# Layer 1: one tile in every second round gathered by the sync engine instead of by the gather queue

A Trainium2 kernel in raw Bass, reviewed for correctness before it was run.

## The reference

~~~python
import numpy as np
import jax
import jax.numpy as jnp
def _softmax(x, axis=-1):
    return jax.nn.softmax(x, axis=axis)
def _gelu(x):
    return jax.nn.gelu(x, approximate=True)
def _silu(x):
    return jax.nn.silu(x)
def _sigmoid(x):
    return jax.nn.sigmoid(x)
def _layernorm(x, axis=-1, eps=1e-05):
    m = jnp.mean(x, axis=axis, keepdims=True)
    v = jnp.var(x, axis=axis, keepdims=True)
    return (x - m) / jnp.sqrt(v + eps)
def _scatter_add(tgt, idx, src, axis=0):
    return tgt.at[idx].add(src)
def _segment_sum(src, seg, n):
    return jax.ops.segment_sum(src, seg, n)
kernel_name = 'mk_gnn_resnorm_d2_gnn_r8_6564ee'
def setup_inputs(seed: int=0):
    np.random.seed(seed)
    _w = jnp.asarray
    def _rec_inputs():
        import jax
        import jax.numpy as jnp
        _gk = jax.random.key(seed)
        x = -0.000202 + 1 * jax.random.normal(jax.random.fold_in(_gk, 1), (12500, 256), jnp.float32)
        src = jax.random.randint(jax.random.fold_in(_gk, 2), (200000,), 0, 12500, jnp.int32)
        dst = jax.random.randint(jax.random.fold_in(_gk, 3), (200000,), 0, 12500, jnp.int32)
        _o = jnp.argsort(dst, stable=True)
        src = src[_o]
        dst = dst[_o]
        return (x, src, dst)
    x, src, dst = _rec_inputs()
    def _L0_gnn_setup():
        import jax, jax.numpy as jnp
        import numpy as np
        N_NODES = 3125
        N_EDGES = 50000
        D = 256
        key = jax.random.key(seed)
        k1, k2, k3, k4, k5 = jax.random.split(key, 5)
        feat = jax.random.normal(k1, (N_NODES, D), dtype=jnp.float32)
        src = jax.random.randint(k2, (N_EDGES,), 0, N_NODES, dtype=jnp.int32)
        dst = jax.random.randint(k3, (N_EDGES,), 0, N_NODES, dtype=jnp.int32)
        a = float(np.sqrt(6.0 / (D + D)))
        W1 = jax.random.uniform(k4, (D, D), minval=-a, maxval=a, dtype=jnp.float32)
        W2 = jax.random.uniform(k5, (D, D), minval=-a, maxval=a, dtype=jnp.float32)
        b = jnp.zeros((D,), dtype=jnp.float32)
        return {'feat': feat, 'W1': W1, 'W2': W2, 'b': b, 'src': src, 'dst': dst}
    _L0_gnn_all = _L0_gnn_setup()
    _L0_gnn_in = {k: v for k, v in _L0_gnn_all.items() if k in ('W1', 'W2', 'b')}
    del _L0_gnn_all
    def _L1_gnn_setup():
        import jax, jax.numpy as jnp
        import numpy as np
        N_NODES = 12500
        N_EDGES = 200000
        IN_DIM = 256
        OUT_DIM = 256
        key = jax.random.key(seed)
        k1, k2, k3 = jax.random.split(key, 3)
        x = jax.random.normal(k1, (N_NODES, IN_DIM), dtype=jnp.float32)
        limit = 0.1 * np.sqrt(6.0 / (IN_DIM + OUT_DIM))
        W = jax.random.uniform(k2, (OUT_DIM, IN_DIM), dtype=jnp.float32, minval=-limit, maxval=limit)
        b = jnp.zeros((OUT_DIM,), dtype=jnp.float32)
        edge_index = jax.random.randint(k3, (2, N_EDGES), 0, N_NODES, dtype=jnp.int64)
        return {'x': x, 'W': W, 'b': b, 'edge_index': edge_index}
    _L1_gnn_all = _L1_gnn_setup()
    _L1_gnn_in = {k: v for k, v in _L1_gnn_all.items() if k in ('W', 'b')}
    del _L1_gnn_all
    return {'x': x, 'src': src, 'dst': dst, 'L0_gnn_W1': _L0_gnn_in['W1'], 'L0_gnn_W2': _L0_gnn_in['W2'], 'L0_gnn_b': _L0_gnn_in['b'], 'L1_gnn_W': _L1_gnn_in['W'], 'L1_gnn_b': _L1_gnn_in['b']}
def reference(x, src, dst, L0_gnn_W1, L0_gnn_W2, L0_gnn_b, L1_gnn_W, L1_gnn_b):
    import jax
    import jax.numpy as jnp
    def _L0_gnn_ref(feat, W1, W2, b, src, dst):
        import jax, jax.numpy as jnp
        import numpy as np
        N_NODES = 3125
        N_EDGES = 50000
        D = 256
        n = feat.shape[0]
        ones = jnp.ones(src.shape[0], dtype=feat.dtype)
        out_deg = jnp.maximum(jax.ops.segment_sum(ones, src, num_segments=n), 1.0)
        in_cnt = jax.ops.segment_sum(ones, dst, num_segments=n)
        t1 = feat @ W1
        msg = t1[src] + feat[src] * feat[dst] @ W2
        scale = jnp.sqrt(out_deg[src]) * jnp.sqrt(out_deg[dst])
        msg = msg / scale[:, None]
        agg = jax.ops.segment_sum(msg, dst, num_segments=n)
        embed = jnp.where(in_cnt[:, None] > 0, t1 + agg, jnp.zeros_like(t1))
        embed = embed + b
        embed = jax.nn.leaky_relu(embed, negative_slope=0.01)
        norm = jnp.linalg.norm(embed, axis=1, keepdims=True)
        embed = embed / jnp.maximum(norm, 1e-12)
        return embed
    def _L1_gnn_ref(x, W, b, edge_index):
        import jax, jax.numpy as jnp
        import numpy as np
        N_NODES = 12500
        N_EDGES = 200000
        IN_DIM = 256
        OUT_DIM = 256
        num_nodes = x.shape[0]
        src, tgt = (edge_index[0], edge_index[1])
        xt = jnp.einsum('ni,oi->no', x, W) + b
        out = jax.ops.segment_sum(xt[src], tgt, num_segments=num_nodes)
        deg = jax.ops.segment_sum(jnp.ones_like(tgt, dtype=x.dtype), tgt, num_segments=num_nodes)
        out = out / (deg + 1.0)[:, None]
        return out
    edge_index = jnp.stack([src, dst])
    x = _layernorm(x + _L0_gnn_ref(x, L0_gnn_W1, L0_gnn_W2, L0_gnn_b, src, dst), axis=-1)
    x = _layernorm(x + _L1_gnn_ref(x, L1_gnn_W, L1_gnn_b, edge_index), axis=-1)
    return x
_drawn_inputs = setup_inputs
def setup_inputs(seed=0):
    import zlib
    import numpy as np
    out = dict(_drawn_inputs(seed))
    spreads = {'L0_gnn_b': (0.0, 0.8), 'L1_gnn_b': (0.0, 0.1)}
    factors = {'L0_gnn_W2': 3.893}
    for name, (base, spread) in spreads.items():
        noise = np.random.default_rng([zlib.crc32(name.encode()), seed]).standard_normal(out[name].shape)
        drawn = base * np.exp(spread * noise) if base else spread * noise
        out[name] = jnp.asarray(drawn.astype(out[name].dtype))
    for name, factor in factors.items():
        out[name] = (out[name] * factor).astype(out[name].dtype)
    return out
~~~

## The kernel before

This version passed the check below.

Parts that the change does not touch are left out, as marked.

~~~python
import concourse.bass as bass
from concourse import mybir
from contextlib import ExitStack
F32, BF16, I32 = mybir.dt.float32, mybir.dt.bfloat16, mybir.dt.int32
ALU = mybir.AluOpType
ACT = mybir.ActivationFunctionType
AX = mybir.AxisListType
P = 128
D = 256
KF = D // P
NODES = 12500
EDGES = 200000
NW = -(-NODES // P)
NPAD = NW * P
LAST_ROWS = NODES - (NW - 1) * P
ROUNDS = NW // 2
U = 32
TILES = ROUNDS * U
GT = 8
GR = U // GT
GROUPS = TILES // GT
DW = D + 1
PITCH = 264
ACC_W = NW + 1
BLOCKS = -(-TILES // P)
FULL_TILES = EDGES // P
LAST_EDGES = EDGES - FULL_TILES * P
LAST_BLOCK_TILES = TILES - (BLOCKS - 1) * P
PAD_SRC = NPAD - 1
PAD_DST = NODES
HB = 16
SB = 7
STEP_BATCHES = 69
STEP_TILES = 480
SRC_BATCHES = (TILES - STEP_TILES) // HB
HI = NW
GPB = P // GT
LAST_K = 1
FIND_K = 0
FIND_U = 8
TURN_U = 24
LAST_TURN_U = 18
LAST_MIX_U = 20
ENDS = ROUNDS - 1
AHEAD = 3
HOTS = 4
SUMS = 4
QT = U // 4
FINAL = -(-EDGES // P) - (ROUNDS - 1) * U
X_CHUNKS = [(w, w + 7) for w in range(0, NW, 7)]
KEPT = 6
KEPT_ROUNDS = ROUNDS - 2
KEPT_TILES = KEPT * KEPT_ROUNDS
UNIT = 3
KEPT_UNITS = KEPT_TILES // UNIT
UNITS = U * PITCH // (UNIT * D)
X_EVERY = 4
BASES_AT = 78
NAT_AT = NW * D - 4 * BLOCKS * P
KE = KEPT * P
DUMP = NPAD
LOOP_FIRST, LOOP_END = 2, ROUNDS - 1
def gnn(nc, x, src, dst, w1, w2, b0, wl, b1, out):
    table = [nc.dram_tensor("scaled_x", (NPAD, D), F32, kind="Internal").ap(),
             nc.dram_tensor("x1", (NPAD, D), F32, kind="Internal").ap()]
    kept = nc.dram_tensor("kept_rows", (KEPT_ROUNDS, P, KEPT * D), F32, kind="Internal").ap()
    base_dram = nc.dram_tensor("group_bases", (BLOCKS * GPB,), I32, kind="Internal").ap()
    sums_dram = [nc.dram_tensor(f"sums{n}", (NPAD + P, DW), F32, kind="Internal").ap() for n in range(2)]
    with ExitStack() as ctx:
        def sb(name, shape, dt=F32):
            return ctx.enter_context(nc.sbuf_tensor(name, shape, dt))
        def sem(name):
            return ctx.enter_context(nc.semaphore(name))
        big = sb("big", [P, ACC_W * DW])
        acc = big[:, :].rearrange("p (w f) -> p w f", w=ACC_W)
        x_all = big[:, 0:NW * D].rearrange("p (w f) -> p w f", w=NW)
        ring = sb("ring", [P, U, PITCH])
        ring_flat = ring[:, :, :].rearrange("p u f -> p (u f)")
        early = [ring_flat[:, n * UNIT * D:(n + 1) * UNIT * D] for n in range(UNITS)]
        staging = big[:, NAT_AT:NW * D]
        nat = [staging[:, n * BLOCKS * P:(n + 1) * BLOCKS * P] for n in range(2)]
        nat_i = [staging[:, (2 + n) * BLOCKS * P:(3 + n) * BLOCKS * P].bitcast(I32) for n in range(2)]
        first_src = sb("first_src", [P, KEPT], I32)
        src_col = sb("src_col", [P, TILES + U], I32)
        dst_col = sb("dst_col", [P, TILES])
        dst_rel = sb("dst_rel", [P, TILES + AHEAD * GT])
        src_lo = sb("src_lo", [P, TILES], BF16)
        src_hi = sb("src_hi", [P, TILES], BF16)
        place_hot = dst_col[:, 0:KE]
        place_src = dst_col[:, KE:2 * KE].bitcast(I32)
        hot_space = sb("hot_space", [P, HOTS, GT, P])
        hot = hot_space[:, :, :, :].rearrange("p b t n -> p (b t n)").bitcast(BF16)[:, 0:2 * HB * (P + HI)].rearrange(
# ... lines 93 to 99 left out
        step_digits = halves[:, :, :, :].rearrange("p s h f -> p (s h f)")[:, 0:2 * STEP_TILES].rearrange(
            "p (d t) -> p d t", d=2)
        idx = sb("idx", [P, U], I32)
        ident = sb("ident", [P, P])
        lower = sb("lower", [P, P])
# ... lines 105 to 109 left out
        epsilon = sb("epsilon", [P, 1])
        bounds = sb("bounds", [P, 2, BLOCKS])
        gmin = sb("gmin", [BLOCKS, GPB])
        gmax = sb("gmax", [BLOCKS, GPB])
        floor_i = sb("floor_i", [BLOCKS, GPB], I32)
        floor_late = sb("floor_late", [BLOCKS, GPB // GR, GR - LAST_K - 1], I32)
        floor_f = sb("floor_f", [BLOCKS, GPB])
        gmin_i = sb("gmin_i", [BLOCKS, GPB], I32)
        bad = sb("bad", [BLOCKS, 4])
        flag = sb("flag", [1, 1], I32)
        base_row = sb("base_row", [1, BLOCKS * GPB], I32)
        block_row = sb("block_row", [1, BLOCKS * GPB], I32)
        base_row_f = sb("base_row_f", [1, BLOCKS * GPB])
        here_mask = sb("here_mask", [P, 2, GROUPS])
        r = sb("r", [P, NW])
        r_kept = sb("r_kept", [P, KEPT * (KEPT_ROUNDS + 1)])
        root = sb("root", [P, NW])
        columns = sb("columns", [P, P])
        w1_s = sb("w1_s", [P, KF, D])
        w2_s = sb("w2_s", [P, KF, D])
        wt_s = sb("wt_s", [P, KF, D])
        b0_s = sb("b0_s", [P, D])
        b1_s = sb("b1_s", [P, D])
        x_t = [sb(f"x_t{n}", [P, D]) for n in range(2)]
        a_t = [sb(f"a_t{n}", [P, 2, KF, P]) for n in range(2)]
        out_t = [sb(f"out_t{n}", [P, D]) for n in range(2)]
        sums_space = sb("sums_space", [P, KEPT * NW])
        sums_t = sums_space[:, 0:2 * DW].rearrange("p (s f) -> p s f", s=2)
        block_hot = sums_space[:, :].rearrange("p (b t n) -> p b t n", b=2, t=UNIT)
        x_now = [x_t[n][:, :] for n in range(2)]
        x_last = [sums_space[:, n * D:(n + 1) * D] for n in range(2)]
        mask_last = sb("mask_last", [P, 2])
        wl_s = [a_t[n][:, 0, :, :] for n in range(2)]
        e = [sb(f"e{n}", [P, D]) for n in range(2)]
        step_rows = [e[n][:, 0:HI] for n in range(2)]
        scal = sb("scal", [P, 8])
        pair = [scal[:, 2 * n:2 * n + 2] for n in range(4)]
        stats = sb("stats", [P, 2, 6])
        mv = sb("mv", [P, 2, 2])
        banks = ctx.enter_context(nc.psum_tensor("banks", [P, 8, 512], F32))
# ... lines 150 to 190 left out
        first_in = sem("first_in")
        early_in = [sem(f"early_in{n}") for n in range(UNITS)]
        kept_out = [sem(f"kept_out{n}") for n in range(UNITS)]
        kept_in = sem("kept_in")
        kept_scaled = sem("kept_scaled")
        places_in = sem("places_in")
        places_made = sem("places_made")
        places_found = sem("places_found")
        r_kept_made = sem("r_kept_made")
        ring_ones = sem("ring_ones")
        x_scaled_act = sem("x_scaled_act")
        x_scaled = sem("x_scaled")
        table_stored = [sem(f"table_stored{c}") for c in range(len(X_CHUNKS))]
        acc_zeroed_act = sem("acc_zeroed_act")
        acc_zeroed = sem("acc_zeroed")
        idx_ready = sem("idx_ready")
        rows_in = [sem(f"rows_in{u}") for u in range(U)]
        gather_turn = sem("gather_turn")
        sync_turn = sem("sync_turn")
        dst_hot_made = sem("dst_hot_made")
        groups_done = sem("groups_done")
        groups_added = sem("groups_added")
        act_turn = sem("act_turn")
        x_in = [sem(f"x_in{n}") for n in range(2)]
        sums_in = sem("sums_in")
        stored = [sem(f"stored{n}") for n in range(2)]
        out_ready = [sem(f"out_ready{n}") for n in range(2)]
        a_ready = [sem(f"a_ready{n}") for n in range(2)]
        mixed = sem("mixed")
        sums_taken = sem("sums_taken")
        halves_turned = sem("halves_turned")
        projected = sem("projected")
        square_ready = sem("square_ready")
        norm_ready = sem("norm_ready")
        var_ready = sem("var_ready")
        var_rooted = sem("var_rooted")
        table1_whole = sem("table1_whole")
# ... lines 228 to 238 left out
        block = ctx.enter_context(nc.Block())
        def group_no(layer, i, k):
            return layer * GROUPS + i * GR + k
        def node_no(layer, m):
            return layer * ROUNDS + m
        @block.sync
        def _(sp):
            for s in range(2):
                sp.sem_inc(stored[s], 16)
            sp.dma_start(first_src[:, :], src[U * P:U * P + KE].rearrange("(t p) -> p t", p=P),
                         allow_slow_non_contiguous=True).then_inc(first_in, 16)
            sp.wait_ge(edges_padded, 1)
            for n, edges in enumerate((src, dst)):
# ... lines 252 to 259 left out
            def load_x_chunk(first, end):
# ... lines 261 to 265 left out
                if end == NW:
                    sp.dma_start(x_all[0:LAST_ROWS, NW - 1, :], x[(NW - 1) * P:NODES, :]).then_inc(x_loaded, 16)
            def load_weights():
                sp.dma_start(w1_s[:, :, :], w1.rearrange("(k p) n -> p k n", p=P)).then_inc(weights_loaded, 16)
# ... lines 270 to 292 left out
            def load_x(layer, m, w, s):
                if layer == 1:
                    rows = table[1][bass.ds(w * P, P), :]
                    sp.dma_start(x_t[s][:, :], rows).then_inc(x_in[s], 16)
                elif isinstance(w, int) and w == NW - 1:
                    sp.dma_start(x_t[s][0:LAST_ROWS, :], x[w * P:NODES, :]).then_inc(x_in[s], 16)
                else:
                    sp.dma_start(x_t[s][:, :], x[bass.ds(w * P, P), :]).then_inc(x_in[s], 16)
            def store(layer, m, w, s):
                sp.wait_ge(out_ready[s], node_no(layer, m) + 1)
                if layer == 0:
                    sp.dma_start(table[1][bass.ds(w * P, P), :], out_t[s][:, :]).then_inc(stored[s], 16)
                elif isinstance(w, int) and w == NW - 1:
                    sp.dma_start(out[w * P:NODES, :], out_t[s][0:LAST_ROWS, :]).then_inc(stored[s], 16)
                else:
                    sp.dma_start(out[bass.ds(w * P, P), :], out_t[s][:, :]).then_inc(stored[s], 16)
            def load_x_last(layer):
                first = (NW - 2) * P
                rows = table[1] if layer else x
                for n in range(2):
                    sp.wait_ge(x_in[n], 16 * (node_no(layer, ENDS - 1) + 1))
                sp.dma_start(x_last[0], rows[first:first + P, :]).then_inc(x_in[0], 16)
                sp.dma_start(x_last[1][0:LAST_ROWS, :], rows[first + P:NODES, :]).then_inc(x_in[1], 16)
            def next_pair(layer, m, last=False):
                sp.wait_ge(var_ready, node_no(layer, m) + 1)
                for s in range(0 if last else 2):
                    load_x(layer, m + 1, 2 * m + 2 + s, s)
                for s in range(2):
                    store(layer, m, 2 * m + s, s)
            def layer_end(layer):
                for s in range(2):
                    sp.wait_ge(stored[s], 16 * ((layer + 1) * ROUNDS + 1))
                if layer == 0:
                    sp.sem_inc(table1_whole, 1)
            def sum_rows(layer, s, w):
                sp.dma_start(sums_t[:, s, :], sums_dram[layer][bass.ds(w * P, P), :]).then_inc(sums_in, 16)
            def load_kept(i):
                sp.wait_ge(groups_done, group_no(0, i - 1, 0) + 1)
                sp.dma_start(ring[:, 0:KEPT, 0:D], kept[bass.ds(i - 1, 1), :, :].rearrange(
                    "a p (t f) -> p (a t) f", t=KEPT)).then_inc(kept_in, 16)
            def load_places(i):
                if not (isinstance(i, int) and i == 1):
                    sp.wait_ge(places_made, i - 1)
                sp.dma_start(place_src[:, :], src[bass.ds(i * U * P, KE)].rearrange("(a n) -> a n", a=1)
                             .to_broadcast([P, KE])).then_inc(places_in, 16)
            def middle_round(layer, i, kept_ahead=False, places_ahead=False):
                if kept_ahead:
                    load_kept(i + 1)
                if places_ahead:
                    load_places(i + 2)
                next_pair(layer, i - 1)
            sp.wait_ge(flag_made, 1)
            disordered = sp.value_load(flag[0:1, 0:1], min_val=0, max_val=1)
            with sp.If(disordered == 0):
                for c in range(len(X_CHUNKS)):
                    sp.wait_ge(table_stored[c], 16)
                sp.wait_ge(ring_ones, 1)
                for layer in range(2):
                    for s in range(2):
                        load_x(layer, 0, s, s)
                    if layer == 0:
                        load_places(1)
                        load_kept(1)
                        load_places(2)
                        load_kept(2)
                        load_places(3)
                    next_pair(layer, 0)
                    with sp.Fori(LOOP_FIRST, KEPT_ROUNDS - 1) as i:
                        middle_round(layer, i, layer == 0, layer == 0)
                    middle_round(layer, KEPT_ROUNDS - 1, layer == 0)
                    middle_round(layer, KEPT_ROUNDS)
                    load_x_last(layer)
                    next_pair(layer, ROUNDS - 2, last=True)
                    for s in range(2):
                        store(layer, ROUNDS - 1, NW - 2 + s, s)
                    layer_end(layer)
            with sp.Else():
                sp.wait_ge(acc_zeroed, 1)
                for n in range(2):
                    sp.dma_start(sums_dram[n][0:NPAD, :].rearrange("(p w) f -> p (w f)", p=P),
                                 big[:, 0:NW * DW]).then_inc(sums_zeroed, 16)
                    sp.dma_start(sums_dram[n][NPAD:NPAD + P, :], zeros[:, :]).then_inc(sums_zeroed, 16)
                for layer in range(2):
                    sp.wait_ge(tile_over, (layer + 1) * TILES + 1)
                    for s in range(2):
                        load_x(layer, 0, s, s)
                    for s in range(2):
                        sum_rows(layer, s, s)
                    with sp.Fori(0, ROUNDS - 2) as m:
                        next_pair(layer, m)
                        for s in range(2):
                            sum_rows(layer, s, 2 * m + 2 + s)
                    next_pair(layer, ROUNDS - 2)
                    for s in range(2):
                        sum_rows(layer, s, NW - 2 + s)
# ... lines 388 to 391 left out
        def _(g):
            nc.gpsimd.iota(lane[:, :], pattern=[[0, 1]], base=0, channel_multiplier=1,
                           allow_small_or_imprecise_dtypes=True).then_inc(consts_made, 1)
            nc.gpsimd.iota(floor_i[:, :], pattern=[[2 * P, GPB // GR], [0, GR]], base=-2 * P,
                           channel_multiplier=2 * P * (GPB // GR)).then_inc(consts_made, 1)
            nc.gpsimd.iota(floor_late[:, :, :], pattern=[[2 * P, GPB // GR], [0, GR - LAST_K - 1]], base=0,
                           channel_multiplier=2 * P * (GPB // GR)).then_inc(consts_made, 1)
            nc.gpsimd.iota(dump_row[:, :], pattern=[[0, 1]], base=DUMP, channel_multiplier=1,
                           allow_small_or_imprecise_dtypes=True).then_inc(consts_made, 1)
            nc.gpsimd.memset(ident[:, :], 0.0).then_inc(consts_made, 1)
            nc.gpsimd.memset(lower[:, :], 1.0).then_inc(consts_made, 1)
# ... lines 403 to 405 left out
            nc.gpsimd.iota(columns[:, :], pattern=[[1, P]], base=0, channel_multiplier=0,
                           allow_small_or_imprecise_dtypes=True).then_inc(consts_made, 1)
            nc.gpsimd.memset(between[:, :], 0.0).then_inc(consts_made, 1)
            g.wait_ge(consts_made, 11)
# ... lines 410 to 413 left out
            for n, (value, offset) in enumerate(((0.25, 0), (-0.25, 1), (0.25, 1 - P))):
                g.wait_ge(consts_made, 13 + n)
                nc.gpsimd.affine_select(out=between[:, :], in_=between[:, :], compare_op=ALU.not_equal, fill=value,
                                        base=offset, pattern=[[-1, P]], channel_multiplier=1).then_inc(consts_made, 1)
            def gather_quarter(layer, i, q, end=U, first=0):
                g.wait_ge(idx_ready, (layer * ROUNDS + i) * 4 + q + 1)
                g.sem_inc(gather_turn, 1)
                for u in range(max(q * QT, first), min((q + 1) * QT, end)):
                    g.indirect_dma_start(ring[:, u, 0:D], None, table[layer],
                                         bass.IndirectOffsetOnAxis(ap=idx[:, u:u + 1], axis=0)).then_inc(rows_in[u], 16)
            def gather_kept(n):
                place, t = n // UNIT % UNITS, n % UNIT
                if t == 0 and n >= UNITS * UNIT:
                    g.wait_ge(kept_out[place], 16 * (n // (UNITS * UNIT)))
                tile = (n // KEPT + 1) * U + n % KEPT
                sources = first_src[:, n:n + 1] if n < KEPT else src_col[:, tile:tile + 1]
                g.indirect_dma_start(early[place][:, t * D:(t + 1) * D], None, x,
                                     bass.IndirectOffsetOnAxis(ap=sources, axis=0)).then_inc(early_in[place], 16)
            g.wait_ge(first_in, 16)
            for n in range(KEPT):
                gather_kept(n)
            g.wait_ge(edges_in_cols, 1)
            for n in range(KEPT, KEPT_TILES):
                gather_kept(n)
            for place in range(UNITS):
                g.wait_ge(kept_out[place], 16 * len(range(place, KEPT_UNITS, UNITS)))
            g.wait_ge(idx_ready, 4)
            for c in range(len(X_CHUNKS)):
                g.wait_ge(table_stored[c], 16)
            g.wait_ge(flag_made, 1)
            disordered = g.value_load(flag[0:1, 0:1], min_val=0, max_val=1)
            with g.If(disordered == 0):
                for layer in range(2):
                    if layer == 1:
                        g.wait_ge(table1_whole, 1)
                    for i in range(2):
                        for q in range(4):
                            gather_quarter(layer, i, q, first=KEPT if layer == 0 and i == 1 else 0)
                    with g.Fori(LOOP_FIRST, LOOP_END) as i:
                        for q in range(4):
                            gather_quarter(layer, i, q, first=0 if layer else KEPT)
                    for q in range(4):
                        gather_quarter(layer, ROUNDS - 1, q, FINAL)
            with g.Else():
                g.wait_ge(sums_zeroed, 64)
                g.sem_inc(tile_over, 1)
                for layer in range(2):
                    if layer == 1:
                        g.wait_ge(table1_whole, 1)
                    with g.Fori(0, TILES) as t:
                        g.wait_ge(one_idx_ready, layer * TILES + t + 1)
                        g.sem_inc(gather_turn, 1)
                        g.indirect_dma_start(ring[:, 0, 0:D], None, table[layer],
                                             bass.IndirectOffsetOnAxis(ap=idx[:, 0:1], axis=0)).then_inc(row_in, 16)
                        g.wait_ge(comb_ready, layer * TILES + t + 1)
                        g.sem_inc(gather_turn, 1)
                        g.indirect_dma_start(sums_dram[layer],
                                             bass.IndirectOffsetOnAxis(ap=idx[:, 1:2], axis=0), ring[:, 1, 0:DW], None,
                                             compute_op=ALU.add).then_inc(row_added, 16)
                        g.wait_ge(row_added, 16 * (layer * TILES + t + 1))
                        g.sem_inc(tile_over, 1)
        @block.scalar
        def _(act):
# ... lines 477 to 483 left out
            nc.scalar.copy(idx[:, :], src_col[:, 0:U]).then_inc(idx_ready, 4)
            def step_batch(n, half, tiles=SB):
                act.wait_ge(steps_used, n + 1)
                act.sem_inc(act_turn, 1)
# ... lines 488 to 518 left out
            def refill(layer, i, q):
                act.wait_ge(groups_done, group_no(layer, i, q) + 1)
                act.sem_inc(act_turn, 1)
                nc.scalar.copy(idx[:, q * QT:(q + 1) * QT],
                               src_col[:, bass.ds(i * U + U + q * QT, QT)]).then_inc(idx_ready, 1)
            def clear_sums(m):
                act.wait_ge(mixed, 2 * m + 2)
# ... lines 526 to 531 left out
            def take_turned(layer, m):
                parts = 2 if layer == 0 else 1
                for s in range(2):
                    act.wait_ge(halves_turned, 2 * node_no(layer, m) + s + 1)
                    if s == 0:
                        act.wait_ge(projected, 2 * node_no(layer, m) + 2)
                    act.sem_inc(act_turn, 1)
                    nc.scalar.copy(a_t[s][:, 0:parts, :, :].rearrange("p h k n -> p (h k n)"),
                                   turned[s][:, 0:parts * D]).then_inc(a_ready[s], 1)
            def roots(layer, m):
                if layer == 0:
                    act.wait_ge(square_ready, m + 1)
                    nc.scalar.activation(pair[2], pair[1], ACT.Sqrt).then_inc(norm_ready, 1)
                act.wait_ge(var_ready, node_no(layer, m) + 1)
                nc.scalar.activation(pair[3], mv[:, :, 1], ACT.Sqrt, bias=epsilon[:, 0:1]).then_inc(var_rooted, 1)
            def scale_kept(i):
# ... lines 548 to 554 left out
                last.then_inc(kept_scaled, 1)
            def round_(layer, i, sums, ended, with_kept=False, last=False):
                if with_kept:
                    scale_kept(i)
                for q in range(4):
                    if sums and q == LAST_K + 1:
                        if layer == 0 and not last:
                            clear_sums(i - 1)
                        elif layer == 1:
                            act.wait_ge(groups_added, group_no(layer, i, LAST_K + 1) + SUMS)
                            take_sums(i - 1, acc[:, bass.ds(2 * i - 2, 2), :])
                    if sums and q == (LAST_K + 1 if last else GR - 1):
# ... lines 567 to 592 left out
            with act.Else():
                for layer in range(2):
                    with act.Fori(0, TILES) as t:
                        act.wait_ge(tile_over, layer * TILES + t + 1)
                        act.sem_inc(act_turn, 1)
                        nc.scalar.copy(idx[:, 0:1], src_col[:, bass.ds(t, 1)]).then_inc(one_idx_ready, 1)
                    with act.Fori(0, ROUNDS) as m:
                        if layer == 1:
                            act.wait_ge(sums_in, 32 * (node_no(layer, m) + 1))
                            take_sums(m, sums_t)
                        take_turned(layer, m)
                        roots(layer, m)
        @block.vector
        def _(v):
            def ordered():
                v.drain()
            def hot_batch(n, batch, half):
                v.wait_ge(hot_used, n + 1)
                for digit, hots, size in ((src_lo, lo_hot, P), (src_hi, hi_hot, HI)):
# ... lines 612 to 737 left out
            for place in range(UNITS):
                v.wait_ge(kept_out[place], 16 * len(range(place, KEPT_UNITS, UNITS)))
            nc.vector.memset(ring[:, :, D:DW], 1.0).then_inc(ring_ones, 1)
            def load_block(i, k):
                return v.value_load(block_row[0:1, bass.ds(i * GR + k, 1)], min_val=0, max_val=NW - 1)
            def add_group(layer, i, k, block):
                v.wait_ge(groups_done, group_no(layer, i, k) + 1)
                for n in range(2):
                    here = big[:, bass.ds((block + n) * DW, DW)]
                    last = nc.vector.scalar_tensor_tensor(here, group_sum(k % SUMS), here_mask[:, n, bass.ds(i * GR + k, 1)],
                                                          here, ALU.mult, ALU.add)
                last.then_inc(groups_added, 1)
            def mix(m, sums, xs=x_now, mask=pair[0], last=False):
                two = bass.ds(2 * m, 2)
                nc.vector.scalar_tensor_tensor(mask, sums[:, :, D], 0.0, r[:, two], ALU.is_gt, ALU.mult)
# ... lines 753 to 761 left out
            def finish_sums(layer, m, sums, xs=x_now, mask=scal, results=project):
                for s in range(2):
                    v.wait_ge(stored[s], 16 * (node_no(layer, m) + 1))
                if layer == 0:
                    v.wait_ge(projected, 2 * m + 4)
# ... lines 767 to 779 left out
                else:
# ... lines 781 to 786 left out
                    for s in range(2):
                        v.wait_ge(x_in[s], 16 * (node_no(1, m) + 1))
                        nc.vector.scalar_tensor_tensor(e[s][:, :], b1_s[:, :], scal[:, 4 + s:5 + s], xs[s],
                                                       ALU.mult, ALU.add)
# ... lines 791 to 814 left out
            def norm(layer, m):
                v.wait_ge(var_rooted, node_no(layer, m) + 1)
                nc.vector.reciprocal(pair[3], pair[3])
                ordered()
# ... lines 819 to 821 left out
                ordered()
            def round_(layer, i, sums, ended, find=False, last=False):
                block = load_block(i, 0)
                for k in range(GR):
# ... lines 826 to 847 left out
            with v.If(disordered == 0):
                v.wait_ge(acc_zeroed_act, 1)
                ordered()
                for layer in range(2):
                    if layer == 1:
                        v.wait_ge(acc_zeroed, ROUNDS)
                    round_(layer, 0, False, False, layer == 0)
                    round_(layer, 1, True, False, layer == 0)
# ... lines 856 to 870 left out
            with v.Else():
# ... lines 872 to 874 left out
                for layer in range(2):
                    with v.Fori(0, TILES) as t:
                        n = layer * TILES + t
                        v.wait_ge(tile_over, n + 1)
                        nc.vector.tensor_copy(scal[:, 5:6], dst_col[:, bass.ds(t, 1)]).then_inc(dcol_ready, 1)
                        ordered()
                        v.wait_ge(drow_spread, n + 1)
# ... lines 882 to 898 left out
                    with v.Fori(0, ROUNDS) as m:
                        v.wait_ge(sums_in, 32 * (node_no(layer, m) + 1))
                        if layer == 0:
                            mix(m, sums_t)
# ... lines 903 to 906 left out
        def _(pe):
# ... lines 908 to 911 left out
            def turn_edges(n):
# ... lines 913 to 917 left out
                last.then_inc(edges_turned, 1)
            def hist_batch(n, half, first, last_one):
                pe.wait_ge(hot_made, n + 1)
                for t in range(HB):
                    last = nc.tensor.matmul(hist, lo_hot[half][:, t, :], hi_hot[half][:, t, :],
                                            start=first and t == 0, stop=last_one and t == HB - 1)
                last.then_inc(hot_used, 1)
            def step_batch(n, half, first, last_one, tiles=SB):
                pe.wait_ge(steps_made, n + 1)
                for t in range(tiles):
# ... lines 928 to 946 left out
            pe.wait_ge(step_diffs_made, 1)
            nc.tensor.matmul(hist, between[:, :], step_rows[1], start=False, stop=True).then_inc(counts_whole, 1)
            pe.wait_ge(bounds_read, 1)
            pe.wait_ge(weights_loaded, 96)
# ... lines 951 to 955 left out
            nc.tensor.matmul(banks[0:1, 2, 0:1], bad[:, 0:1], ones[0:BLOCKS, 0:1],
                             start=True, stop=True).then_inc(bad_summed, 1)
            pe.wait_ge(bases_float, 1)
            nc.tensor.matmul(banks[:, 7, P:P + GROUPS], ones[0:1, :], base_row_f[:, 0:GROUPS],
                             start=True, stop=True).then_inc(bases_spread, 1)
            def turn_halves(layer, m):
                for s in range(2):
# ... lines 963 to 972 left out
            def products(layer, m, results=project):
                weights = (w1_s, w2_s) if layer == 0 else (wt_s,)
                for s in range(2):
                    pe.wait_ge(a_ready[s], node_no(layer, m) + 1)
                    parts = [(a_t[s][:, h, k, :], w[:, k, :]) for h, w in enumerate(weights) for k in range(KF)]
                    for n, (left, right) in enumerate(parts):
                        last = nc.tensor.matmul(results[s], left, right, start=n == 0, stop=n == len(parts) - 1)
                    last.then_inc(projected, 1)
            def find_places(i):
                pe.wait_ge(places_made, i)
                for t in range(KEPT):
                    last = nc.tensor.matmul(found[:, t // UNIT, t % UNIT, :], place_hot[:, t * P:(t + 1) * P], r[:, :],
                                            start=True, stop=True)
                last.then_inc(places_found, 1)
            def round_(layer, i, finish, end=U, with_kept=False, find=False, last_one=False):
                for k in range(GR):
                    pe.wait_ge(dst_hot_made, group_no(layer, i, k) + 1)
                    pe.wait_ge(groups_added, group_no(layer, i, k) + 1)
                    tiles = range(k * GT, min((k + 1) * GT, end))
                    for u in tiles:
                        if with_kept and u < KEPT:
                            pe.wait_ge(kept_scaled, i)
                        elif u < KEPT:
                            rounds_before = (layer * 2 + i) if layer else (0 if isinstance(i, int) and i == 0 else 1)
                            pe.wait_ge(rows_in[u], 16 * (rounds_before + 1))
                        else:
                            rounds_before = layer * (ROUNDS if u < FINAL else ROUNDS - 1) + i
                            pe.wait_ge(rows_in[u], 16 * (rounds_before + 1))
                        last = nc.tensor.matmul(group_sum(k % SUMS), dst_hot[:, k % HOTS, u - k * GT, :], ring[:, u, 0:DW],
                                                start=u == tiles[0], stop=u == tiles[-1])
                        if u == tiles[-1]:
                            last.then_inc(groups_done, 1)
                        if find and u == FIND_U - 1:
                            find_places(i + 1)
                        if finish and u == (LAST_TURN_U if last_one else TURN_U) - 1:
                            if find:
                                pe.wait_ge(r_kept_made, i + 1)
                            turn_halves(layer, i - 1)
                        if finish and u == (LAST_MIX_U if last_one else U) - 1:
                            products(layer, i - 1)
            pe.wait_ge(r_made, 1)
            pe.wait_ge(w_copied, 1)
            pe.wait_ge(ring_ones, 1)
            pe.wait_ge(flag_made, 1)
            disordered = pe.value_load(flag[0:1, 0:1], min_val=0, max_val=1)
            with pe.If(disordered == 0):
                for layer in range(2):
                    first = layer == 0
                    round_(layer, 0, False, find=first)
                    round_(layer, 1, True, with_kept=first, find=first)
                    with pe.Fori(LOOP_FIRST, KEPT_ROUNDS) as i:
                        round_(layer, i, True, with_kept=first, find=first)
                    round_(layer, KEPT_ROUNDS, True, with_kept=first)
                    round_(layer, ROUNDS - 1, True, FINAL, last_one=True)
                    turn_halves(layer, ROUNDS - 1)
                    products(layer, ROUNDS - 1, project_last)
            with pe.Else():
                for layer in range(2):
                    with pe.Fori(0, TILES) as t:
                        n = layer * TILES + t
                        pe.wait_ge(dcol_ready, n + 1)
                        nc.tensor.matmul(banks[:, 0, 0:P], scal[:, 5:6].to_broadcast([P, P]), ident[:, :],
                                         start=True, stop=True).then_inc(drow_spread, 1)
                        pe.wait_ge(same_ready, n + 1)
                        pe.wait_ge(row_in, 16 * (n + 1))
                        nc.tensor.matmul(banks[:, 1, 0:DW], same(ring), ring[:, 0, 0:DW],
                                         start=True, stop=True).then_inc(combined, 1)
                    with pe.Fori(0, ROUNDS) as m:
                        turn_halves(layer, m)
                        products(layer, m)
def same(ring):
    return ring[:, 2, 0:P]
_INS = ["x", "src", "dst", "L0_gnn_W1", "L0_gnn_W2", "L0_gnn_b", "L1_gnn_W", "L1_gnn_b"]
def kernel(**inputs):
    import numpy as np
    import concourse.bacc as bacc
    from concourse import mybir as mb
    from concourse.bass_utils import run_bass_kernel_spmd
    nc = bacc.Bacc("TRN2", target_bir_lowering=False, num_devices=1)
    arrays, args = {}, []
    for name in _INS:
        a = np.ascontiguousarray(inputs[name])
        arrays[f"in_{name}"] = a
        args.append(nc.dram_tensor(f"in_{name}", a.shape, mb.dt.from_np(a.dtype), kind="ExternalInput").ap())
    result = nc.dram_tensor("result", (NODES, D), mb.dt.float32, kind="ExternalOutput").ap()
# ... lines 1058 to 1061 left out
~~~

## The change

The Pool engine's indirect gathers pace layer 1, so the change takes tile `HAND_U` of each odd round from 3 to 47 away from it. The sync engine loads that tile's 128 source numbers into a spare row, reads them into registers 32 at a time, and fetches each row of `table[1]` with its own DMA into spare space in `src_lo`. When the previous round has finished with the ring slot, one DMA moves the whole tile into `ring[:, HAND_U, 0:D]` and PE waits on `hand_over` for it. The x loads and result stores of layer 1 are spread between these parts so that the sync queue keeps serving the vector engine.

~~~diff
--- before.py
+++ after.py
@@ -59,8 +59,11 @@
 NAT_AT = NW * D - 4 * BLOCKS * P
 KE = KEPT * P
 DUMP = NPAD
 LOOP_FIRST, LOOP_END = 2, ROUNDS - 1
+HANDS = (ROUNDS - 1) // 2
+HAND_U = U - 1
+HAND_ROWS = 32
 def gnn(nc, x, src, dst, w1, w2, b0, wl, b1, out):
     table = [nc.dram_tensor("scaled_x", (NPAD, D), F32, kind="Internal").ap(),
              nc.dram_tensor("x1", (NPAD, D), F32, kind="Internal").ap()]
     kept = nc.dram_tensor("kept_rows", (KEPT_ROUNDS, P, KEPT * D), F32, kind="Internal").ap()
@@ -124,8 +127,10 @@
         r = sb("r", [P, NW])
         r_kept = sb("r_kept", [P, KEPT * (KEPT_ROUNDS + 1)])
         root = sb("root", [P, NW])
         columns = sb("columns", [P, P])
+        hand_rows = src_lo[:, 0:2 * D].bitcast(F32)
+        hand_src = columns[0:1, :].bitcast(I32)
         w1_s = sb("w1_s", [P, KF, D])
         w2_s = sb("w2_s", [P, KF, D])
         wt_s = sb("wt_s", [P, KF, D])
         b0_s = sb("b0_s", [P, D])
@@ -205,8 +210,11 @@
         acc_zeroed = sem("acc_zeroed")
         idx_ready = sem("idx_ready")
         rows_in = [sem(f"rows_in{u}") for u in range(U)]
         gather_turn = sem("gather_turn")
+        hand_src_in = sem("hand_src_in")
+        hand_in = sem("hand_in")
+        hand_over = sem("hand_over")
         sync_turn = sem("sync_turn")
         dst_hot_made = sem("dst_hot_made")
         groups_done = sem("groups_done")
         groups_added = sem("groups_added")
@@ -312,14 +320,21 @@
                 for n in range(2):
                     sp.wait_ge(x_in[n], 16 * (node_no(layer, ENDS - 1) + 1))
                 sp.dma_start(x_last[0], rows[first:first + P, :]).then_inc(x_in[0], 16)
                 sp.dma_start(x_last[1][0:LAST_ROWS, :], rows[first + P:NODES, :]).then_inc(x_in[1], 16)
-            def next_pair(layer, m, last=False):
+            def next_x(layer, m):
                 sp.wait_ge(var_ready, node_no(layer, m) + 1)
-                for s in range(0 if last else 2):
+                for s in range(2):
                     load_x(layer, m + 1, 2 * m + 2 + s, s)
+            def store_pair(layer, m):
                 for s in range(2):
                     store(layer, m, 2 * m + s, s)
+            def next_pair(layer, m, last=False):
+                if last:
+                    sp.wait_ge(var_ready, node_no(layer, m) + 1)
+                else:
+                    next_x(layer, m)
+                store_pair(layer, m)
             def layer_end(layer):
                 for s in range(2):
                     sp.wait_ge(stored[s], 16 * ((layer + 1) * ROUNDS + 1))
                 if layer == 0:
@@ -334,8 +349,32 @@
                 if not (isinstance(i, int) and i == 1):
                     sp.wait_ge(places_made, i - 1)
                 sp.dma_start(place_src[:, :], src[bass.ds(i * U * P, KE)].rearrange("(a n) -> a n", a=1)
                              .to_broadcast([P, KE])).then_inc(places_in, 16)
+            def load_hand_src(h):
+                sp.dma_start(hand_src, src[bass.ds(((2 * h + 1) * U + HAND_U) * P, P)].rearrange("(a n) -> a n", a=1)
+                             ).then_inc(hand_src_in, 16)
+            def hand_part(h, part, load_next=False):
+                if part == 0:
+                    sp.wait_ge(hand_src_in, 16 * h)
+                    sp.sem_inc(sync_turn, 1)
+                first = part * HAND_ROWS
+                _, rows = nc.values_load_multi_w_load_instructions(
+                    hand_src[:, first:first + HAND_ROWS], engines=[mybir.EngineType.SP], min_val=0, max_val=NODES - 1,
+                    skip_runtime_bounds_check_because="a source is a node's number, as for the gathers")
+                if load_next:
+                    load_hand_src(h + 1)
+                for n, row in enumerate(rows):
+                    sp.dma_start(hand_rows[first + n:first + n + 1, :],
+                                 table[1][bass.ds(row, 1), :]).then_inc(hand_in, 16)
+            def pass_hand(h):
+                sp.wait_ge(hand_in, 16 * P * h)
+                sp.sem_inc(sync_turn, 1)
+                sp.wait_ge(groups_done, group_no(1, 2 * h, GR - 1) + 1)
+                sp.dma_start(ring[:, HAND_U, 0:D], hand_rows).then_inc(hand_over, 16)
+            def hand_free(h):
+                sp.wait_ge(hand_over, 16 * h)
+                sp.sem_inc(sync_turn, 1)
             def middle_round(layer, i, kept_ahead=False, places_ahead=False):
                 if kept_ahead:
                     load_kept(i + 1)
                 if places_ahead:
@@ -355,12 +394,34 @@
                         load_kept(1)
                         load_places(2)
                         load_kept(2)
                         load_places(3)
-                    next_pair(layer, 0)
-                    with sp.Fori(LOOP_FIRST, KEPT_ROUNDS - 1) as i:
-                        middle_round(layer, i, layer == 0, layer == 0)
-                    middle_round(layer, KEPT_ROUNDS - 1, layer == 0)
+                        next_pair(layer, 0)
+                        with sp.Fori(LOOP_FIRST, KEPT_ROUNDS - 1) as i:
+                            middle_round(layer, i, True, True)
+                        middle_round(layer, KEPT_ROUNDS - 1, True)
+                    else:
+                        load_hand_src(1)
+                        hand_part(1, 0)
+                        hand_part(1, 1)
+                        with sp.Fori(1, HANDS - 1) as h:
+                            hand_part(h, 2)
+                            next_x(layer, 2 * h - 2)
+                            hand_part(h, 3, load_next=True)
+                            store_pair(layer, 2 * h - 2)
+                            pass_hand(h)
+                            hand_free(h)
+                            hand_part(h + 1, 0)
+                            next_x(layer, 2 * h - 1)
+                            hand_part(h + 1, 1)
+                            store_pair(layer, 2 * h - 1)
+                        hand_part(HANDS - 1, 2)
+                        next_x(layer, ROUNDS - 5)
+                        hand_part(HANDS - 1, 3)
+                        store_pair(layer, ROUNDS - 5)
+                        pass_hand(HANDS - 1)
+                        next_pair(layer, ROUNDS - 4)
+                        next_pair(layer, ROUNDS - 3)
                     middle_round(layer, KEPT_ROUNDS)
                     load_x_last(layer)
                     next_pair(layer, ROUNDS - 2, last=True)
                     for s in range(2):
@@ -448,11 +509,17 @@
                         g.wait_ge(table1_whole, 1)
                     for i in range(2):
                         for q in range(4):
                             gather_quarter(layer, i, q, first=KEPT if layer == 0 and i == 1 else 0)
-                    with g.Fori(LOOP_FIRST, LOOP_END) as i:
-                        for q in range(4):
-                            gather_quarter(layer, i, q, first=0 if layer else KEPT)
+                    if layer == 0:
+                        with g.Fori(LOOP_FIRST, LOOP_END) as i:
+                            for q in range(4):
+                                gather_quarter(layer, i, q, first=KEPT)
+                    else:
+                        with g.Fori(1, HANDS) as h:
+                            for half in range(2):
+                                for q in range(4):
+                                    gather_quarter(layer, 2 * h + half, q, U - half)
                     for q in range(4):
                         gather_quarter(layer, ROUNDS - 1, q, FINAL)
             with g.Else():
                 g.wait_ge(sums_zeroed, 64)
@@ -994,8 +1061,12 @@
                             pe.wait_ge(kept_scaled, i)
                         elif u < KEPT:
                             rounds_before = (layer * 2 + i) if layer else (0 if isinstance(i, int) and i == 0 else 1)
                             pe.wait_ge(rows_in[u], 16 * (rounds_before + 1))
+                        elif layer == 1 and u == HAND_U and not (isinstance(i, int) and i < 2):
+                            pe.wait_ge(rows_in[u], 16 * (ROUNDS - 1 + (i >> 1) + 2))
+                            if not (isinstance(i, int) and i < 3):
+                                pe.wait_ge(hand_over, 16 * (i - 1 >> 1))
                         else:
                             rounds_before = layer * (ROUNDS if u < FINAL else ROUNDS - 1) + i
                             pe.wait_ge(rows_in[u], 16 * (rounds_before + 1))
                         last = nc.tensor.matmul(group_sum(k % SUMS), dst_hot[:, k % HOTS, u - k * GT, :], ring[:, u, 0:DW],
@@ -1019,9 +1090,11 @@
                 for layer in range(2):
                     first = layer == 0
                     round_(layer, 0, False, find=first)
                     round_(layer, 1, True, with_kept=first, find=first)
-                    with pe.Fori(LOOP_FIRST, KEPT_ROUNDS) as i:
+                    if layer == 1:
+                        round_(layer, LOOP_FIRST, True)
+                    with pe.Fori(LOOP_FIRST + layer, KEPT_ROUNDS) as i:
                         round_(layer, i, True, with_kept=first, find=first)
                     round_(layer, KEPT_ROUNDS, True, with_kept=first)
                     round_(layer, ROUNDS - 1, True, FINAL, last_one=True)
                     turn_halves(layer, ROUNDS - 1)
~~~

## The check

The check is the build for the chip, then a run in the instruction-level simulator with its race detector on. The run must end, and the outputs must be finite and agree with the reference within bounds. The ways it can end:

A. it passes
B. a data race: two accesses to the same memory (SBUF, PSUM or DRAM) that nothing orders, a PSUM bank conflict among them
C. a semaphore race: a wait that different increments can meet, or an increment or clear that is not ordered with a wait and can change what the wait sees
D. deadlock or hang: instructions wait on each other for ever, whether the build finds the cycle, the simulator stops, or the run times out
E. NaN or inf turns up in an output or on the way
F. wrong values: finite, but they differ from the reference by more than the check allows
G. a read of memory that was never written or still holds another tile's data, or an access out of bounds
H. the build refuses the kernel: no space, an operand or instruction that the hardware rules do not allow, or a check of the builder such as low-precision accumulation
I. the chip stops the program with an error

## The review, before the run

Numbers: NW = 98, ROUNDS = 49, KEPT_ROUNDS = 47, HANDS = 24, FINAL = 27. Hands h = 1..23 serve rounds 3, 5, ..., 47.

**Hand counts: safe.**
- `hand_src_in`: loads 1..23 are issued one at a time, each after the wait for the one before.
- `hand_in`: each hand has four parts of 32 DMAs, which matches `16 * P * h`. The next hand starts only after `hand_free(h)`. The largest wait is 47104, below the 50176 that the fallback already uses.
- `hand_rows` is reused only after `hand_over`. The last hand needs no free.

**`rows_in[31]`: safe.** Layer 0 gives 48 gathers, rounds 0 and 1 of layer 1 give two, and each even round 2h gives one. PE waits for `ROUNDS - 1 + (i >> 1) + 2`: 51 at i = 2, 73 at i = 46 and 47. `hand_over` is 16·1 at i = 3 and 16·23 at i = 47.

**Ring slot 31: safe.** `pass_hand` waits for group (2h, 3), the last reader. The next gather is behind PE's wait on `hand_over`, then `groups_done`, the refill and `idx_ready`.

**Indices: safe.** The last hand tile is 47·32 + 31 = 1535, inside the real edges. Partition p takes edge tile·128 + p, as the gathers do.

**Aliases.** `src_lo` serves the source histogram before the rounds. `columns` is the doubtful one: the code that makes `dst_hot` is not shown. If it still reads `columns` in layer 1, overwriting row 0 is a race too.

**Build.** 32 live registers and `>>` on a loop value carry some risk.

**x loads and stores in layer 1: not safe.** List m over the sync program:
- The loop `sp.Fori(1, HANDS - 1)` runs h = 1..22 and serves 2h−2 and 2h−1, so m = 0..43.
- Then `next_x(layer, ROUNDS - 5)` and its store serve 44.
- `next_pair(layer, ROUNDS - 4)` serves 45.
- `next_pair(layer, ROUNDS - 3)` serves 46.
- The shared line `middle_round(layer, KEPT_ROUNDS)` follows for both layers. It calls `next_pair(layer, i - 1)` with i = 47, which is **46 again**.

The old sequence was 0, 1..44, 45, 46, then 47 with `last=True`. The new one serves 46 twice, and every wait in the second pass is already met (`var_ready` 96, `out_ready` 96), so nothing stops it.

What the second pass does:
- It loads blocks 94 and 95 into `x_t[0]` and `x_t[1]` again. Between the two loads SP waits only for `out_ready` and, already met, `var_ready`, never for `x_in`. The two DMA writes to `x_t[s]` are unordered. The Trainium skill's page on DMA says the same queue does not order two DMAs.
- The vector's wait for m = 47 is `x_in` ≥ 16·97, which the first load meets, so its reads of `x_t` race with the second load.
- It stores `out_t` to blocks 92 and 93 again. The vector may overwrite `out_t` for m = 47 once `stored` reaches 16·97 (1 initial + 49 + 47), which the first store provides. The second store's read is therefore unordered with that write, and the two stores to `out` are unordered with each other.
- `x_in` and `stored` stay 16 too high. The wait for m = 48 (16·98) can be met before `load_x_last` lands, and `load_x_last`'s own wait for 16·97 can be met by a mix of increments. That is a semaphore race as well, but the second load's write into `x_t` should conflict before its increments count.

The values would probably come out right, since the repeated transfers carry the same bytes. There is no hang, because the counts are only too high. The race detector is what should object.

Least trusted place: the tail of the sync engine's layer 1 branch, where it joins the shared `middle_round(layer, KEPT_ROUNDS)`.

A 5%, B 71%, C 13%, D 2%, E 0.5%, F 2%, G 0.5%, H 5.5%, I 0.5%

Forecast: B.

## The result

The version failed with a data race.

~~~text
RaceCondition: Single-core race (core 0)
WRITE(x_t0) without proper synchronization with prior op WRITE(x_t0) that updates x_in0 to 1552, but this WRITE only waited on x_in0 >= 1536. Both are SDMA packets (numbered per (queue, engine) ring, over the whole run, in the order their producers registered them): prior is packets on HWDGE queue of SP (qSPDynamicHW) engines 0,1,2,3,4,5,6,7,8,9,10,11,12,13,14,15 (#3590 on engine 0); current is packets on HWDGE queue of SP (qSPDynamicHW) engines 0,1,2,3,4,5,6,7,8,9,10,11,12,13,14,15 (#3594 on engine 0): same ring (engine 0), but no packet from #3590 up to (not including) #3594 carries DMB or W [cut]
Prior Instruction I-2378 :  SP DMACopy wait:S[var_ready]>=96 out=[dt.float32@x_t0_set:[[256, 128], [1, 256]]] in=[dt.float32@x1_set+3080192:[[256, 128], [1, 256]]] queue=qSPDynamicHW mode=Copy oob_is_err=True cce_op=AluOpType.bypass single_packet=False ant_dge_precooked=True  update:S[x_in0]+=16
Current Instruction I-2385 :  SP DMACopy wait:S[var_ready]>=96 out=[dt.float32@x_t0_set:[[256, 128], [1, 256]]] in=[dt.float32@x1_set+3080192:[[256, 128], [1, 256]]] queue=qSPDynamicHW mode=Copy oob_is_err=True cce_op=AluOpType.bypass single_packet=False ant_dge_precooked=True  update:S[x_in0]+=16
~~~

## The repair

A later version passed the same check. Against the failing version:

~~~diff
--- before.py
+++ after.py
@@ -414,19 +414,18 @@
                             next_x(layer, 2 * h - 1)
                             hand_part(h + 1, 1)
                             store_pair(layer, 2 * h - 1)
                         hand_part(HANDS - 1, 2)
                         next_x(layer, ROUNDS - 5)
                         hand_part(HANDS - 1, 3)
                         store_pair(layer, ROUNDS - 5)
                         pass_hand(HANDS - 1)
                         next_pair(layer, ROUNDS - 4)
-                        next_pair(layer, ROUNDS - 3)
                     middle_round(layer, KEPT_ROUNDS)
                     load_x_last(layer)
                     next_pair(layer, ROUNDS - 2, last=True)
                     for s in range(2):
                         store(layer, ROUNDS - 1, NW - 2 + s, s)
                     layer_end(layer)
             with sp.Else():
                 sp.wait_ge(acc_zeroed, 1)
                 for n in range(2):
~~~

## Why

The fault is that the sync engine serves pair m = 46 of layer 1 twice.

**The arithmetic.** With ROUNDS = 49, HANDS = 24 and KEPT_ROUNDS = 47, layer 1's new branch covers m in this order:
- `sp.Fori(1, HANDS - 1)` runs h = 1..22. It calls `next_x` and `store_pair` with 2h−2 and 2h−1, so it serves m = 0..43.
- `next_x(layer, ROUNDS - 5)` and its `store_pair` serve m = 44.
- `next_pair(layer, ROUNDS - 4)` serves m = 45.
- `next_pair(layer, ROUNDS - 3)` serves m = 46.

The branch then joins a line that both layers share, `middle_round(layer, KEPT_ROUNDS)`. It calls `next_pair(layer, i - 1)` with i = 47, which is m = 46 again.

Before the change, the loop and `middle_round(layer, KEPT_ROUNDS - 1, layer == 0)` ended at m = 45. The shared line was then the only one to serve 46.

**How the message arises.** `next_x(1, 46)` waits for `var_ready` ≥ 49 + 46 + 1 = 96, and both instructions in the message show that wait. It loads blocks 94 and 95. The source offset 3080192 equals 256 · 128 · 94 in both, so they are the same transfer.

By then `x_in[0]` counts 49 loads of layer 0 and 47 loads of layer 1 before it, 96 · 16 = 1536. The vector engine waits for that value for m = 46, before it can raise `var_ready` to 96. The first load takes the semaphore to 97 · 16 = 1552.

The second load waits for that same `var_ready` value, which is already met. Between the two, SP otherwise waits only for `out_ready` ≥ 96, the signal that `out_t` is ready for m = 46. SP does not wait for 1552 before the second load, so two writes to `x_t0` are unordered.

The packet numbers #3590 and #3594 fit one load pair and one store pair, four DMAs of the same pass. The tool adds that the two share a ring, but that no packet from the first up to the second carries the ordering marks it looks for (its text is cut there).

**The repair.** It deletes one line, `next_pair(layer, ROUNDS - 3)`, and changes nothing else. The sequence becomes 0..43, 44, 45, then 46 from the shared line, then 47 with `last=True`. The second writer no longer exists, so the fault is cured and not hidden behind an extra wait.

The counts are restored too:
- Without the repair, the wait on `x_in` for m = 48 (16 · 98) can be met with the duplicate load's increments, before `load_x_last` has landed.
- Without it, `stored` ends at 100 increments against the last wait of 16 · 99, so `layer_end` could pass with a store still in flight.

The repaired version passes with the rest of the scheme unchanged: `hand_src` in `columns`, `hand_rows` in `src_lo`, the 32 row registers, and the shifts of `i` in PE's waits. None of these caused the failure.

**Not settled.** The run stopped at the first conflict. Whether the repeated stores, the reads of `x_t` or the early waits would have been reported next, or would have changed a value, was not run.

## On a chip

Harm is possible but depends on timing. The repeated load alone writes the same bytes, but the second store may read `out_t` after the vector engine has begun m = 47, and m = 48 may read `x_last` before it has landed, either of which could give wrong rows. This rests on the code's counts and on the Trainium skill's page on DMA, which says that one queue does not order two DMAs; no chip run is shown.

## The review in hindsight

The review was right in letter and place. The deciding step was listing every m that the sync program serves and not stopping at the end of the new branch: "`next_pair(layer, i - 1)` with i = 47, which is **46 again**". It then chose between a data race and a semaphore race by order in time, saying that the second write into `x_t` conflicts "before its increments count". The message bears that out.

Two of its doubts, the use of `columns` for `hand_src` and the build risk of 32 registers and `>>`, are closed by the repaired version's pass. It noted that `stored` stays too high but did not follow that to `layer_end`, which waits for 16 · 99 on `stored` while 100 increments of 16 arrive, so that last wait is weakened too. This does not change the forecast.

## What to carry to other kernels

When a loop is split into a new branch with its own tail, write out every index that the branch serves and continue through the shared code where the branches join again. A step served twice need not hang: its waits may already be met, and its extra increments can let later waits pass early. Sharing one queue does not order two DMAs into the same bytes of a buffer, even when they carry the same data; a wait between them for the first one's full completion count, by the issuing engine or by an engine whose later signal it waits for, does.
